# A change to a kernel

A Trainium2 kernel in raw Bass. Each change is traced through the code before it is run; then its result is given, and at the end why.

## The inputs

From the reference program:

~~~python
kernel_name = 'mk_macaron_d1_jaxref_r4_b3d023'
~~~

The reference program's inputs, by name, type and shape:

~~~text
L0_attn_x: float32 [2, 4096, 256]
L0_attn_Wk: float32 [256, 256]
L0_attn_bk: float32 [256]
L0_attn_Wv: float32 [256, 256]
L0_attn_bv: float32 [256]
L0_attn_ln_g: float32 [256]
L0_attn_ln_b: float32 [256]
L0_attn_Wo: float32 [256, 256]
L0_attn_bo: float32 [256]
L0_ffn_W_r: float32 [256, 256]
L0_ffn_W_k: float32 [256, 256]
L0_ffn_W_v: float32 [256, 256]
L0_ffn_mu_r: float32 [256]
L0_ffn_mu_k: float32 [256]
~~~

## The kernel

This version passes the check below. Parts that the changes do not touch are left out, as marked.

~~~python
from contextlib import ExitStack
import concourse.bass as bass
from concourse import mybir
F32 = mybir.dt.float32
F32R = mybir.dt.float32r
BF16 = mybir.dt.bfloat16
I32 = mybir.dt.int32
ALU = mybir.AluOpType
ACT = mybir.ActivationFunctionType
P = 128
LN_EPS = 1e-5
NORM_EPS = 1e-12
STAT = 6
def need(engine, semaphore, count):
    if isinstance(count, int) and count <= 0:
        return
    engine.wait_ge(semaphore, count)
def rounds(engine, n, before, peel, body):
    def has(done, left):
        return lambda b, d: b + d >= -2 * done and b + d < 2 * (left + 1)
# ... lines 21 to 33 left out
    return bass.AP(tensor=first.tensor, offset=first.offset,
                   ap=[list(first.ap[0]), [(c - a) * n, 2], [(b - a) * n, 2], [1, n]])
def at(j, b, d):
    return j + (b + d) // 2, (b + d) % 2
def macaron(nc, x, w_kv, w_o, w_r, w_k, w_v, columns, out):
    B, L, D = x.shape
    FC = D // P
    NT = L // P
    Q = D // 4
    CT = 4
    CW = CT * P
    NJ = NT // CT
    NP = NT // 2
    NS = B * NJ
    MS = B * NP
    assert B == 2 and D == 2 * P and L % CW == 0
    with ExitStack() as ctx:
        def sb(name, shape, dt=F32):
            return ctx.enter_context(nc.sbuf_tensor(name, shape, dt))
        def sem(name):
            return ctx.enter_context(nc.semaphore(name))
        res = sb("res", [P, B * NT * D])
        wkv = sb("wkv", [P, FC, 2 * D])
        wo = sb("wo", [P, FC, D])
        wffn = sb("wffn", [P, 3, FC, D])
        wffn_hi = sb("wffn_hi", [P, 2, FC, D], F32R)
        wffn_lo = sb("wffn_lo", [P, 2, FC, D], F32R)
        cols = sb("cols", [P, 7 * FC])
        lng, lnb = (cols[:, i * FC:(i + 1) * FC] for i in (2, 3))
        cols_less_one = sb("cols_less_one", [P, 2 * FC])
        mur_less_one, muk_less_one = (cols_less_one[:, i * FC:(i + 1) * FC] for i in range(2))
        bias = cols[:, 4 * FC:]
        bias_rest = sb("bias_rest", [P, 3 * FC])
        bias_part = sb("bias_part", [P, 2, 3 * FC], BF16)
        bias_lines = sb("bias_lines", [P, 3 * FC, P])
        bias3 = sb("bias3", [P, 3 * D], BF16)
        ones = sb("ones", [P, P], BF16)
# ... lines 71 to 76 stand in the diff
        minus_half = sb("minus_half", [P, CT])
        minus_one = sb("minus_one", [P, CT])
        eps_tile = sb("eps_tile", [P, CT])
        least = sb("least", [P, 1])
        minus_least = sb("minus_least", [P, 1])
# ... lines 82 to 88 left out
        xn = sb("xn", [P, 2, CT, D])
# ... lines 90 to 99 left out
        gating_buffers = sb("gating_buffers", [P, 2, CT * D])
        gate, gated = (gating_buffers[:, i, :].rearrange("p (t n) -> p t n", n=D) for i in range(2))
        x_st = sb("x_st", [P, CT, STAT])
        x_mv = sb("x_mv", [P, CT, 2])
        x_moments = sb("x_moments", [P, B, NT, 2])
        x_var = sb("x_var", [P, B, NT])
        x_std = sb("x_std", [P, B, NT])
        x_rstd = sb("x_rstd", [P, B, NT])
        x_shift = sb("x_shift", [P, B, NT])
# ... lines 109 to 121 stand in the diff
        kinv = sb("kinv", [P, 2, Q])
        khat = sb("khat", [P, 2, 2, D])
        bprod = xn[:, :, :, :].rearrange("p i t (c n) -> p i (t c) n", n=Q)
        rprod = gating_buffers[:, :, :].rearrange("p i (c n) -> p i c n", n=Q)
        bhalf = sb("bhalf", [P, 2, 2, D])
        rhalf = sb("rhalf", [P, 2, 2, D])
        bound = kact[:, :, :].rearrange("p b (t n) -> p b t n", n=D)
        ret = sb("ret", [P, 2, 2, D])
        normed = sb("normed", [P, 2, D])
        normedT = sb("normedT", [P, FC, 2 * P])
        bank = [ctx.enter_context(nc.psum_tensor(f"bank{i}", [P, 2, 512], F32)) for i in range(4)]
        k_ps, v_ps = bank[1][:, :, :], bank[3][:, :, :]
        transpose_banks, receptance_banks = ([bank[i][:, :, :], bank[2 - i][:, :, :]] for i in (0, 2))
        v_flat = v_ps.rearrange("p h n -> p (h n)")
        v_tok = v_ps.rearrange("p h (t n) -> p (h t) n", n=D)
        t_bank = bank[0][:, 0, :].rearrange("p (f t) -> p f t", f=FC)
        o_bank = bank[0][:, 1, :].rearrange("p (t n) -> p t n", t=2)
        keys = bank[1][:, 0, :].rearrange("p (t n) -> p t n", t=2)
        rt_bank = bank[1][:, 1, :].rearrange("p (f t) -> p f t", f=FC)
        values = [bank[2][:, b, :].rearrange("p (t n) -> p t n", t=2) for b in range(2)]
        memory = [bank[3][:, b, 0:D] for b in range(2)]
        def tiles(tile, n):
            return res[:, bass.ds(tile * D, n * D)].rearrange("p (t n) -> p t n", n=D)
        def rows(dram, b, j, n):
            return dram[b, bass.ds(j * (n * P), n * P), :].rearrange("(t p) n -> p t n", p=P)
        consts_in = sem("consts_in")
        wo_in = sem("wo_in")
        wkv_in = sem("wkv_in")
        consts_pool = sem("consts_pool")
        setup = sem("setup")
        lnb_folded = sem("lnb_folded")
        bias_lines_ready = sem("bias_lines_ready")
# ... lines 154 to 159 stand in the diff
        x_in = [sem(f"x_in{b}") for b in range(2)]
        x_out = [sem(f"x_out{b}") for b in range(2)]
        FFN_SEMS = ["st_done", "stats_done", "var_done", "rstd_done", "shift_done", "xn_done", "T_done", "carry_done", "xnT_done",
# ... lines 163 to 169 stand in the diff
        def for_tiles(name):
            return [sem(f"m_{name}{i}_done") for i in range(2)]
        bprod_done, bhalf_done, bound_done = for_tiles("bprod"), for_tiles("bhalf"), for_tiles("bound")
        rprod_done, rhalf_done, ret_done = for_tiles("rprod"), for_tiles("rhalf"), for_tiles("ret")
        upto_done, after_done = for_tiles("upto"), for_tiles("after")
        def x_ready(engine, stage, b, j):
            if stage == 0:
# ... lines 177 to 185 left out
        def bind_halves(engine, j, b, i):
            s = 2 * j + b
            engine.wait_ge(bprod_done[i], s + 1)
            need(engine, bound_done[i], s)
            p = bprod[:, i, :, :]
            engine.tensor_tensor(quarters(bhalf[:, i, 0, :]), picked(p, BIND_PLUS), picked(p, BIND_MINUS), ALU.subtract)
            engine.tensor_tensor(quarters(bhalf[:, i, 1, :]), picked(p, BIND_REST[0]), picked(p, BIND_REST[1]),
                                 ALU.add).then_inc(bhalf_done[i], 1)
        def bind_total(engine, j, b, i):
# ... lines 195 to 197 left out
            engine.tensor_tensor(bound[:, b, i, :], bhalf[:, i, 0, :], bhalf[:, i, 1, :], ALU.add).then_inc(bound_done[i], 1)
# ... lines 199 to 201 left out
        def ret_halves(engine, j, b, i):
# ... lines 203 to 207 left out
            engine.tensor_tensor(quarters(rhalf[:, i, 1, :]), picked(p, RET_REST[0]), picked(p, RET_REST[1]),
                                 ALU.add).then_inc(rhalf_done[i], 1)
        def ret_total(engine, j, b, i):
# ... lines 211 to 213 left out
            engine.tensor_tensor(ret[:, b, i, :], rhalf[:, i, 0, :], rhalf[:, i, 1, :], ALU.add).then_inc(ret_done[i], 1)
        def key_low(engine, ops, e, j, b):
            s = 2 * j + b
            engine.wait_ge(e["xkhi_done"], s + 1)
            ops.tensor_tensor(xk_lo[:, :, :], xk[:, :, :], xk_hi[:, :, :].bitcast(F32),
                              ALU.subtract).then_inc(e["xklo_done"], 1)
        @block.sync
        def _(sp):
# ... lines 222 to 228 left out
            sp.dma_start(wo[:, :, :], w_o.rearrange("(f p) n -> p f n", p=P)).then_inc(wo_in, 16)
            w_kv_rows = w_kv.rearrange("(f p) n -> p f n", p=P)
            sp.dma_start(wkv[:, :, 0:2 * Q], w_kv_rows[:, :, 0:2 * Q]).then_inc(wkv_in, 16)
            sp.dma_start(wkv[:, :, 2 * Q:3 * Q], w_kv_rows[:, :, 3 * Q:4 * Q]).then_inc(wkv_in, 16)
            sp.dma_start(wkv[:, :, 3 * Q:4 * Q], w_kv_rows[:, :, 2 * Q:3 * Q]).then_inc(wkv_in, 16)
            sp.dma_start(wkv[:, :, D:], w_kv_rows[:, :, D:]).then_inc(wkv_in, 16)
# ... lines 235 to 250 left out
            sp.wait_ge(x_out[0], 16 * NJ)
            sp.wait_ge(x_out[1], 16 * (NJ + 1))
        @block.vector
        def _(dve):
# ... lines 255 to 260 left out
            def split_weights_high():
                dve.wait_ge(consts_in, 16 * 4)
                nc.vector.tensor_scalar(cols_less_one[:, :], cols[:, 0:2 * FC], -1.0, None, ALU.add)
                nc.vector.tensor_scalar(wffn[:, 2, :, :], wffn[:, 2, :, :], 0.5, None, ALU.mult)
                own(nc.vector.tensor_copy(wffn_hi[:, :, :, :], wffn[:, 0:2, :, :]))
            def split_weights_low(first, end):
                nc.vector.tensor_tensor(wffn_lo[:, first:end, :, :], wffn[:, first:end, :, :],
                                        wffn_hi[:, first:end, :, :].bitcast(F32), ALU.subtract).then_inc(weights_ready, 1)
            def prepare_memory():
                dve.wait_ge(lnb_folded, 1)
                own(nc.vector.tensor_tensor(bias[:, 2 * FC:], v_ps[:, 0, 0:FC], bias[:, 2 * FC:], ALU.add))
                own(nc.vector.tensor_copy(bias_part[:, 0, :], bias))
                nc.vector.tensor_copy(bias_lines[:, :, 0], bias_part[:, 0, :])
                own(nc.vector.tensor_tensor(bias_rest[:, :], bias, bias_part[:, 0, :], ALU.subtract))
                own(nc.vector.tensor_copy(bias_part[:, 1, :], bias_rest[:, :]))
                nc.vector.tensor_copy(bias_lines[:, :, 32], bias_part[:, 1, :])
# ... lines 277 to 284 stand in the diff
                r_tok = receptance_banks[stage].rearrange("p h (t n) -> p (h t) n", n=D)
                def stats(j, b):
                    x_ready(dve, stage, b, j)
                    t = tiles(b * NT + j * CT, CT)
                    for i in range(CT):
                        last = nc.vector.bn_stats(st[:, b, i, :], t[:, i, :])
                    last.then_inc(e["st_done"], 1)
                def aggregate(j, b):
                    for i in range(CT):
                        last = nc.vector.bn_aggr(mv[:, b, i, :], st[:, b, i, :])
                    last.then_inc(e["stats_done"], 1)
                def difference(j, b):
                    s = 2 * j + b
                    dve.wait_ge(e["xnT_done"], s + 1)
                    need(dve, e["xr_done"], FC * s)
                    nc.vector.tensor_tensor(diff[:, :, :], xT_ps, xnT[:, b, :, 0:CW], ALU.subtract).then_inc(e["diff_done"], 1)
                def mix(j, b, f, dst, mu_less_one, read, done):
                    s = 2 * j + b
                    dve.wait_ge(e["diff_done"], s + 1)
                    for semaphore, each in read:
                        need(dve, e[semaphore], each * s)
                    nc.vector.scalar_tensor_tensor(dst[:, f, :], diff[:, f, :], mu_less_one[:, f:f + 1], xT_ps[:, f, :],
                                                   ALU.mult, ALU.add).then_inc(e[done], 1)
                def square(j, b, o):
                    s = 2 * j + b
                    dve.wait_ge(e["relu_done"], 2 * s + o + 1)
                    need(dve, e["v_done"], 2 * s)
                    nc.vector.tensor_tensor(kact[:, o, :], relu_k[:, o, :], k_ps[:, o, :], ALU.mult).then_inc(e["kact_done"], 1)
                def gating(j, b):
# ... lines 314 to 316 left out
                    need(dve, e["res_done"], s)
                    nc.vector.tensor_tensor(gated, v_tok, gate, ALU.mult).then_inc(e["gated_done"], 1)
# ... lines 319 to 322 left out
                def own_wait(s):
                    need(dve, e["shift_done"], s - 1)
                    dve.wait_ge(e["st_done"], s + 1)
# ... lines 326 to 330 left out
                def memory_stats(j, b):
                    s = 2 * j + b
                    dve.wait_ge(e["res_done"], s + 1)
                    t = tiles(b * NT + j * CT, CT)
                    for i in range(CT):
# ... lines 336 to 347 stand in the diff
                    mix_key(0, 0, 1)
                    meanwhile()
                    mix_receptance(0, 0, 0)
                    mix_receptance(0, 0, 1)
                    key_low(dve, nc.vector, e, 0, 0)
                def body(j, has):
                    for b in range(2):
                        nj, nb = at(j, b, 1)
                        mixing = has(b, 1)
                        first = not has(b, -1)
                        if has(b, -1):
                            gating(*at(j, b, -1))
# ... lines 360 to 372 left out
                        if stage == 0 and has(b, -1):
                            memory_stats(*at(j, b, -1))
                def steps():
# ... lines 376 to 378 left out
                def last_blocks():
                    dve.wait_ge(e["gate_done"], NS)
                    dve.wait_ge(e["res_done"], NS - 1)
                    for h in range(2):
                        span = slice(h * CT // 2, (h + 1) * CT // 2)
                        dve.wait_ge(e["v_done"], 2 * (NS - 1) + h + 1)
                        nc.vector.tensor_tensor(gated[:, span, :], v_tok[:, span, :], gate[:, span, :],
                                                ALU.mult).then_inc(e["gated_done"], 1)
                        dve.wait_ge(e["gated_done"], NS + h)
                        t = tiles(2 * NT - CT + h * CT // 2, CT // 2)
                        nc.vector.tensor_tensor(t, t, gated[:, span, :], ALU.add).then_inc(last_done, 1)
                return stats_of, memory_stats, first_mix, steps, last_gating, last_blocks
            def mem():
                def x_variance(n, first, end):
                    dve.wait_ge(m["x_moments_done"], 2 * (end // CT))
                    nc.vector.tensor_scalar(x_var[:, :, first:end], x_moments[:, :, first:end, 1], LN_EPS, None,
                                            ALU.add).then_inc(m["x_var_done"], 1)
                def x_scales(n, first, end):
                    dve.wait_ge(m["x_std_done"], n + 1)
                    nc.vector.reciprocal(x_rstd[:, :, first:end], x_std[:, :, first:end]).then_inc(m["x_rstd_done"], 1)
                    dve.wait_ge(m["x_rstd_done"], n + 1)
                    nc.vector.tensor_scalar(x_gain[:, :, first:end], x_rstd[:, :, first:end], 1.0, None, ALU.add)
                    nc.vector.scalar_tensor_tensor(x_shift[:, :, first:end], x_moments[:, :, first:end, 0], -1.0,
                                                   x_rstd[:, :, first:end], ALU.mult, ALU.mult).then_inc(m["x_scales_done"], 1)
                def ln_stats(j, b):
                    s = 2 * j + b
                    need(dve, m["normed_done"], s - 1)
                    for i in range(2):
                        dve.wait_ge(ret_done[i], s + 1)
                        nc.vector.bn_stats(n_st[:, b, i, :], ret[:, b, i, :]).then_inc(m["st_done"], 1)
                def ln_moments(j, b):
                    s = 2 * j + b
# ... lines 411 to 427 stand in the diff
                def key_sum(j, b):
# ... lines 429 to 436 stand in the diff
                    need(dve, m["khat_done"], s)
                    nc.vector.reciprocal(kinv[:, :, :], knorm[:, :, :]).then_inc(m["kinv_done"], 1)
                def key_unit(j, b):
                    s = 2 * j + b
                    dve.wait_ge(m["kinv_done"], s + 1)
                    dve.wait_ge(m["ksq_done"], s + 1)
                    need(dve, rprod_done[1], s - 1)
                    nc.vector.tensor_tensor(khat[:, b, :, :].rearrange("p t (c n) -> p t c n", n=Q),
                                            keys.rearrange("p t (c n) -> p t c n", n=Q),
                                            kinv[:, :, :].unsqueeze(2).to_broadcast([P, 2, 4, Q]), ALU.mult).then_inc(m["khat_done"], 1)
                def all_products(dst, b, i, of, done):
                    nc.vector.tensor_tensor(
                        dst[:, i, :, :].rearrange("p (a b) n -> p a b n", a=4),
                        of.rearrange("p (a n) -> p a n", n=Q).unsqueeze(2).to_broadcast([P, 4, 4, Q]),
                        khat[:, b, i, :].rearrange("p (b n) -> p b n", n=Q).unsqueeze(1).to_broadcast([P, 4, 4, Q]),
                        ALU.mult).then_inc(done, 1)
                def bind(j, b, i):
# ... lines 454 to 456 left out
                    need(dve, bound_done[i], s)
                    all_products(bprod, b, i, values[b][:, i, :], bprod_done[i])
                def retrieve(j, b, i):
                    s = 2 * j + b
                    need(dve, ret_done[i], s)
# ... lines 462 to 472 left out
                def store_x(j, b):
# ... lines 474 to 477 left out
                    nc.vector.tensor_tensor(t, o_bank, t, ALU.add).then_inc(m["x_done"], 1)
                def body(j, has, start_last):
                    for b in range(2):
                        behind = has(b, -1)
                        if not has(b, 1):
                            start_last()
                        if has(b, 1):
                            key_unit(*at(j, b, 1))
                            bind(*at(j, b, 1), 0)
                        retrieve(j, b, 0)
                        if behind:
                            ln_stats(*at(j, b, -1))
                        if has(b, 1):
                            bind(*at(j, b, 1), 1)
                        if behind:
                            own_stats(*at(j, b, -1))
# ... lines 494 to 508 stand in the diff
                    rounds(dve, NP, 2, 2, lambda j, has: body(j, has, start_last))
                def last_layernorm():
                    store_x(NP - 2, 1)
# ... lines 512 to 520 stand in the diff
                return x_variance, x_scales, first_bind, steps, last_layernorm, last_store
            stats_of, memory_stats, first_mix, ffn_steps, last_gating, _ = ffn(0)
            x_variance, x_scales, first_bind, mem_steps, last_layernorm, last_store = mem()
            nc.vector.memset(ones[:, :], 1.0)
            stats_of(0, 0)
            split_weights_high()
            split_weights_low(0, 1)
            stats_of(0, 1)
# ... lines 529 to 534 stand in the diff
            x_scales(0, 0, NT - CT)
            memory_stats(NJ - 1, 1)
            x_variance(1, NT - CT, NT)
            first_bind()
            x_scales(1, NT - CT, NT)
            stats_of, _, first_mix, ffn_steps, _, last_blocks = ffn(1)
# ... lines 541 to 547 left out
            ffn_steps()
            last_blocks()
        @block.scalar
        def _(act):
            tables = 0
            def load_table(function):
                nonlocal tables
                need(act, table_loaded, tables)
                nc.scalar.activation(spare_act[:, :], eps_tile[:, 0:1], function).then_inc(table_loaded, 1)
                tables += 1
            def ffn(stage):
                e = ffn_sems[stage]
                xT_ps = transpose_banks[stage]
                r_tok = receptance_banks[stage].rearrange("p h (t n) -> p (h t) n", n=D)
                def evict_xT(j, b, first):
                    s = 2 * j + b
                    act.wait_ge(e["T_done"], s + 1)
                    need(act, e["diff_done"], s - 1)
                    if not first:
                        nc.scalar.copy(xnT[:, b, :, 0:1], xnT[:, b, :, CW:CW + 1]).then_inc(e["carry_done"], 1)
                        act.wait_ge(e["carry_done"], s - 1)
                    nc.scalar.copy(xnT[:, b, :, 1:CW + 1], xT_ps).then_inc(e["xnT_done"], 1)
                def normalize(j, b):
                    s = 2 * j + b
                    act.wait_ge(e["shift_done"], s + 1)
                    need(act, e["T_done"], s - 1)
                    t = tiles(b * NT + j * CT, CT)
                    for i in range(CT):
                        last = nc.scalar.activation(xn[:, b, i, :], t[:, i, :], ACT.Identity, bias=shift[:, b, i:i + 1],
                                                    scale=rstd[:, b, i:i + 1])
                    last.then_inc(e["xn_done"], 1)
                def key_high(j, b):
                    s = 2 * j + b
                    act.wait_ge(e["xk_done"], FC * (s + 1))
                    need(act, e["k_done"], 2 * s)
                    nc.scalar.copy(xk_hi[:, :, :], xk[:, :, :]).then_inc(e["xkhi_done"], 1)
                def receptance_high(j, b):
                    s = 2 * j + b
                    act.wait_ge(e["xr_done"], FC * (s + 1))
                    need(act, e["r_done"], s)
                    nc.scalar.copy(xr_hi[:, :, :], xr[:, :, :]).then_inc(e["xrhi_done"], 1)
                def relu(j, b, o):
                    s = 2 * j + b
# ... lines 591 to 596 stand in the diff
                    need(act, e["gated_done"], s)
                    nc.scalar.activation(gate, r_tok, ACT.Sigmoid).then_inc(e["gate_done"], 1)
                def first_block(before_key, after_key):
                    evict_xT(0, 0, True)
                    normalize(0, 1)
# ... lines 602 to 606 left out
                    if stage == 1:
                        load_table(ACT.Sigmoid)
                def body(j, has):
                    for b in range(2):
# ... lines 611 to 616 stand in the diff
                            normalize(1, 0)
                        if has(b, 1):
                            key_high(*at(j, b, 1))
                            receptance_high(*at(j, b, 1))
                        sigmoid(j, b)
                        if has(b, 2):
# ... lines 623 to 636 stand in the diff
                    t = tiles(b * NT + j * 2, 2)
                    for i in range(2):
                        last = nc.scalar.activation(m_xn[:, i, :], t[:, i, :], ACT.Identity, bias=x_shift[:, b, bass.ds(j * 2 + i, 1)],
                                                    scale=x_rstd[:, b, bass.ds(j * 2 + i, 1)])
                    last.then_inc(m["xn_done"], 1)
                def add_normalized(j, b):
                    t = tiles(b * NT + j * 2, 2)
                    for i in range(2):
                        last = nc.scalar.activation(t[:, i, :], t[:, i, :], ACT.Identity, bias=x_shift[:, b, bass.ds(j * 2 + i, 1)],
                                                    scale=x_gain[:, b, bass.ds(j * 2 + i, 1)])
                    last.then_inc(m["res_done"], 1)
                def evict_xT(j, b):
                    s = 2 * j + b
                    act.wait_ge(m["T_done"], s + 1)
                    need(act, m["V_done"], s)
                    nc.scalar.copy(m_xnT[:, :, :], t_bank).then_inc(m["xnT_done"], 1)
                def key_square(j, b):
# ... lines 654 to 660 stand in the diff
                    nc.scalar.activation(above[:, :, :], ksum[:, :, :], ACT.Relu, bias=minus_least[:, :]).then_inc(m["above_done"], 1)
                    act.wait_ge(m["above_done"], s + 1)
                    need(act, m["kinv_done"], s)
# ... lines 664 to 674 stand in the diff
                    act.wait_ge(m["nT_done"], s + 1)
# ... lines 676 to 681 stand in the diff
                    normalize(0, 0)
# ... lines 683 to 688 stand in the diff
                    add_normalized(0, 1)
                    key_square(0, 1)
                    key_norm(0, 1)
                    normalize(1, 0)
                    x_std_of(1, NT - CT, NT)
                    act.wait_ge(m["x_scales_done"], 2)
                def body(j, has):
                    for b in range(2):
                        ahead, behind = has(b, 2), has(b, -2)
                        if behind:
                            ret_normalize(j - 1, b)
                        if ahead:
                            evict_xT(j + 1, b)
                        if behind:
# ... lines 703 to 706 left out
                        if has(b, -1):
                            std(*at(j, b, -1))
                        if ahead:
                            key_norm(j + 1, b)
                        if has(b, 3):
                            normalize(*at(j, b, 3))
                def steps():
                    rounds(act, NP, 2, 2, body)
                def last_but_one():
                    evict_nT(NP - 1, 0)
                def last_layernorm():
                    std(NP - 1, 1)
                    ret_normalize(NP - 1, 1)
                    evict_nT(NP - 1, 1)
# ... lines 721 to 727 stand in the diff
            act.wait_ge(bias_rows_ready, 1)
            nc.scalar.copy(bias3[:, 0:2 * Q], v_flat[:, 0:2 * Q])
            nc.scalar.copy(bias3[:, 2 * Q:3 * Q], v_flat[:, 3 * Q:4 * Q])
            nc.scalar.copy(bias3[:, 3 * Q:4 * Q], v_flat[:, 2 * Q:3 * Q])
            nc.scalar.copy(bias3[:, D:], v_flat[:, D:3 * D]).then_inc(bias_rows_ready, 1)
# ... lines 733 to 739 stand in the diff
            first_block(last_but_one, last_layernorm)
            ffn_steps()
        @block.gpsimd
        def _(pool):
            def prepare():
# ... lines 745 to 750 stand in the diff
                nc.gpsimd.memset(minus_half[:, :], -0.5)
                nc.gpsimd.memset(minus_one[:, :], -1.0)
                nc.gpsimd.memset(eps_tile[:, :], LN_EPS)
                nc.gpsimd.memset(least[:, :], NORM_EPS ** 2)
                nc.gpsimd.memset(minus_least[:, :], -NORM_EPS ** 2)
                nc.gpsimd.iota(pos[:, :], pattern=[[P, NT]], base=1, channel_multiplier=1).then_inc(consts_pool, 1)
# ... lines 757 to 764 left out
            def ffn(stage):
                e = ffn_sems[stage]
                xT_ps = transpose_banks[stage]
                r_tok = receptance_banks[stage].rearrange("p h (t n) -> p (h t) n", n=D)
                def inverse_std(j, b):
                    s = 2 * j + b
                    pool.wait_ge(e["stats_done"], s + 1)
                    need(pool, e["xn_done"], s - 1)
                    nc.gpsimd.tensor_tensor(minus_mean[:, b, :], mv[:, b, :, 0], minus_one[:, :], ALU.mult)
                    nc.gpsimd.tensor_tensor(rstd[:, b, :], mv[:, b, :, 1], eps_tile[:, :], ALU.add).then_inc(e["var_done"], 1)
                    pool.wait_ge(e["var_done"], s + 1)
                    nc.gpsimd.tensor_tensor(rstd[:, b, :], rstd[:, b, :], minus_half[:, :], ALU.pow).then_inc(e["rstd_done"], 1)
                    pool.wait_ge(e["rstd_done"], s + 1)
                    nc.gpsimd.tensor_tensor(shift[:, b, :], minus_mean[:, b, :], rstd[:, b, :], ALU.mult).then_inc(e["shift_done"], 1)
                def receptance_low(j, b):
                    s = 2 * j + b
                    pool.wait_ge(e["xrhi_done"], s + 1)
                    nc.gpsimd.tensor_tensor(xr_lo[:, :, :], xr[:, :, :], xr_hi[:, :, :].bitcast(F32),
                                            ALU.subtract).then_inc(e["xrlo_done"], 1)
                def residual(j, b):
                    s = 2 * j + b
                    pool.wait_ge(e["gated_done"], s + 1)
                    t = tiles(b * NT + j * CT, CT)
                    nc.gpsimd.tensor_tensor(t, t, gated, ALU.add).then_inc(e["res_done"], 1)
                def first_block():
                    receptance_low(0, 0)
                    inverse_std(1, 0)
                def body(j, has):
                    for b in range(2):
                        if has(b, 3):
                            inverse_std(*at(j, b, 3))
                        if has(b, -1):
                            residual(*at(j, b, -1))
                        if has(b, 1):
                            key_low(pool, nc.gpsimd, e, *at(j, b, 1))
                            receptance_low(*at(j, b, 1))
                def steps():
                    rounds(pool, NJ, 1, 2, body)
                    if stage == 0:
                        residual(NJ - 1, 1)
                return inverse_std, first_block, steps
            def mem():
# ... lines 807 to 810 left out
                def body(j, has):
                    for b in range(2):
                        if has(b, -1):
                            ret_sum(nc.gpsimd, *at(j, b, -1), 1)
                        if has(b, 1):
                            bind_sum(nc.gpsimd, *at(j, b, 1), 0)
                        ret_sum(nc.gpsimd, j, b, 0)
                        if has(b, 1):
                            bind_sum(nc.gpsimd, *at(j, b, 1), 1)
                rounds(pool, NP, 2, 2, body)
            inverse_std, first_block, ffn_steps = ffn(0)
            inverse_std(0, 0)
            inverse_std(0, 1)
            first_block()
            ffn_steps()
            mem()
            inverse_std, first_block, ffn_steps = ffn(1)
            inverse_std(0, 0)
            inverse_std(0, 1)
            ret_sum(nc.gpsimd, NP - 1, 1, 1)
            first_block()
            ffn_steps()
        @block.tensor
        def _(pe):
            def fold_bias():
                pe.wait_ge(consts_in, 16 * 4)
                pe.wait_ge(wo_in, 16)
                for o in range(FC):
                    for f in range(FC):
                        last = nc.tensor.matmul(v_ps[:, 0, o:o + 1], wo[:, f, o * P:(o + 1) * P], lnb[:, f:f + 1],
# ... lines 841 to 846 stand in the diff
                last.then_inc(bias_rows_ready, 1)
            def parts(out_ap, high, low, f_high, f_low):
                n = 3 * FC
                k = 0
                for f in range(FC):
                    for w, v in ((high, f_high), (low, f_high), (high, f_low)):
                        last = nc.tensor.matmul(out_ap, w(f), v(f), start=k == 0, stop=k == n - 1)
                        k += 1
                return last
            def ffn(stage):
                e = ffn_sems[stage]
                xT_ps = transpose_banks[stage]
                r_tok = receptance_banks[stage].rearrange("p h (t n) -> p (h t) n", n=D)
                def transposes(j, b):
                    s = 2 * j + b
                    pe.wait_ge(e["xn_done"], s + 1)
                    need(pe, e["xnT_done"], s)
                    need(pe, e["xr_done"], FC * s)
                    for f in range(FC):
                        for i in range(CT):
                            last = nc.tensor.transpose(xT_ps[:, f, i * P:(i + 1) * P], xn[:, b, i, f * P:(f + 1) * P], ident[:, :])
                    last.then_inc(e["T_done"], 1)
                def key(j, b):
                    s = 2 * j + b
                    pe.wait_ge(e["xklo_done"], s + 1)
                    need(pe, e["kact_done"], 2 * s)
# ... lines 873 to 876 left out
                def by_token(dst, x, w, first=0, end=CT):
                    for i in range(first, end):
                        for f in range(FC):
                            last = nc.tensor.matmul(dst[:, i, :], x[:, f, i * P:(i + 1) * P], wffn[:, w, f, :],
                                                    start=f == 0, stop=f == FC - 1)
                    return last
                def receptance(j, b):
                    s = 2 * j + b
                    pe.wait_ge(e["xrlo_done"], s + 1)
                    need(pe, e["gate_done"], s)
                    for i in range(CT):
                        last = parts(r_tok[:, i, :],
                                     lambda f: xr_hi[:, f, i * P:(i + 1) * P], lambda f: xr_lo[:, f, i * P:(i + 1) * P],
                                     lambda f: wffn_hi[:, 1, f, :], lambda f: wffn_lo[:, 1, f, :])
                    last.then_inc(e["r_done"], 1)
                def value(j, b):
                    s = 2 * j + b
                    pe.wait_ge(e["kact_done"], 2 * s + 2)
                    need(pe, e["gated_done"], s)
                    by_token(v_tok, kact, 2, 0, CT // 2).then_inc(e["v_done"], 1)
                    by_token(v_tok, kact, 2, CT // 2, CT).then_inc(e["v_done"], 1)
                def body(j, has):
                    for b in range(2):
                        first = not has(b, -1)
                        key(j, b)
                        if stage == 0 and first:
                            pe.wait_ge(weights_ready, 2)
                        if stage == 1 and first:
                            pe.wait_ge(m["x_done"], MS)
# ... lines 906 to 911 stand in the diff
                def steps():
                    rounds(pe, NJ, 1, 2, body)
                return transposes, steps
            def mem(ffn_transposes):
                def transposes(j, b):
                    s = 2 * j + b
                    pe.wait_ge(m["xn_done"], s + 1)
                    need(pe, m["xnT_done"], s)
                    for f in range(FC):
                        for i in range(2):
                            last = nc.tensor.transpose(t_bank[:, f, i * P:(i + 1) * P], m_xn[:, i, f * P:(f + 1) * P], ident[:, :])
                    last.then_inc(m["T_done"], 1)
                def project(dst, col, done):
                    for i in range(2):
                        for f in range(FC):
                            nc.tensor.matmul(dst[:, i, :], m_xnT[:, f, i * P:(i + 1) * P], wkv[:, f, col:col + D],
                                             start=f == 0, stop=False)
                        last = nc.tensor.matmul(dst[:, i, :], ones[:, :], bias3[:, col:col + D], start=False, stop=True)
                    last.then_inc(done, 1)
                def project_keys(j, b):
                    s = 2 * j + b
                    pe.wait_ge(m["xnT_done"], s + 1)
                    need(pe, m["khat_done"], s)
                    project(keys, 0, m["K_done"])
                def project_values(j, b):
                    s = 2 * j + b
                    need(pe, bprod_done[1], s - 1)
# ... lines 939 to 949 left out
                def ret_transposes(j, b):
                    s = 2 * j + b
                    pe.wait_ge(m["normed_done"], s + 1)
                    need(pe, m["normedT_done"], s)
                    for f in range(FC):
                        for i in range(2):
                            last = nc.tensor.transpose(rt_bank[:, f, i * P:(i + 1) * P], normed[:, i, f * P:(f + 1) * P], ident[:, :])
                    last.then_inc(m["nT_done"], 1)
                def output(j, b):
                    s = 2 * j + b
                    pe.wait_ge(m["normedT_done"], s + 1)
                    need(pe, m["x_done"], s)
                    for i in range(2):
                        for f in range(FC):
                            nc.tensor.matmul(o_bank[:, i, :], normedT[:, f, i * P:(i + 1) * P], wo[:, f, :],
                                             start=f == 0, stop=False)
# ... lines 966 to 972 stand in the diff
                    project_keys(0, b)
                    if b == 0:
                        pe.wait_ge(ffn_sems[0]["gate_done"], NS)
                    project_values(0, b)
# ... lines 977 to 979 left out
                def body(j, has):
                    for b in range(2):
                        sum_upto(j, b, 0)
                        if has(b, -1):
                            sum_after(*at(j, b, -1), 1)
# ... lines 985 to 1004 left out
            transposes, ffn_steps = ffn(0)
# ... lines 1006 to 1012 left out
            transposes, ffn_steps = ffn(1)
# ... lines 1014 to 1043 left out
~~~

## The check

Each version is built for the chip and then run in the instruction-level simulator with its race detector on. The run must end, and the outputs must be finite and agree with the reference within bounds. A version can fail by a data race, a semaphore race, a deadlock, NaN or inf, wrong values, a read of memory that it has not written, or a refusal by the build. The simulator fills memory that was never written with NaN and refuses most reads of bytes that still belong to an earlier tile.

## Change 1, to the kernel above

~~~diff
--- before.py
+++ after.py
@@ -71,6 +71,7 @@
         ident = sb("ident", [P, P])
         upto = sb("upto", [P, P])
         after = sb("after", [P, P])
+        mean_of = sb("mean_of", [P, P])
         zeros = sb("zeros", [P, D])
         pos = sb("pos", [P, NT], I32)
         eps_pos = sb("eps_pos", [P, NT])
@@ -109,13 +110,11 @@
         x_gain = sb("x_gain", [P, B, NT])
         n_st = sb("n_st", [P, 2, 2, STAT])
         n_mv = sb("n_mv", [P, 2, 2, 2])
-        n_var = sb("n_var", [P, 2, 2])
         n_std = sb("n_std", [P, 2, 2])
         n_rstd = sb("n_rstd", [P, 2, 2])
-        n_shift = sb("n_shift", [P, 2, 2])
         m_xn = sb("m_xn", [P, 2, D])
         m_xnT = sb("m_xnT", [P, FC, 2 * P])
-        ksq = sb("ksq", [P, 2, D])
+        ksq = sb("ksq", [P, 2, Q, 4])
         ksum = sb("ksum", [P, 2, Q])
         above = sb("above", [P, 2, Q])
         knorm = sb("knorm", [P, 2, Q])
@@ -154,6 +153,7 @@
         bias_rows_ready = sem("bias_rows_ready")
         weights_ready = sem("weights_ready")
         mem_ready = sem("mem_ready")
+        wo_scaled = sem("wo_scaled")
         shift_zeroed = sem("shift_zeroed")
         table_loaded = sem("table_loaded")
         last_done = sem("last_done")
@@ -163,7 +163,7 @@
                     "diff_done", "xk_done", "xkhi_done", "xklo_done", "xr_done", "xrhi_done", "xrlo_done", "k_done",
                     "relu_done", "kact_done", "r_done", "gate_done", "v_done", "gated_done", "res_done"]
         ffn_sems = [{n: sem(f"f{i}_{n}") for n in FFN_SEMS} for i in range(2)]
-        MEM_SEMS = ["x_st_done", "x_mv_done", "x_moments_done", "x_var_done", "x_std_done", "x_rstd_done", "x_scales_done", "st_done", "mv_done", "var_done", "std_done", "rstd_done", "scales_done", "xn_done", "T_done", "xnT_done",
+        MEM_SEMS = ["x_st_done", "x_mv_done", "x_moments_done", "x_var_done", "x_std_done", "x_rstd_done", "x_scales_done", "st_done", "mv_done", "std_done", "rstd_done", "xn_done", "T_done", "xnT_done",
                     "res_done", "K_done", "V_done", "ksq_done", "ksum_done", "above_done", "knorm_done",
                     "kinv_done", "khat_done", "normed_done", "nT_done", "normedT_done", "O_done", "x_done"]
         m = {n: sem(f"m_{n}") for n in MEM_SEMS}
@@ -277,8 +277,12 @@
                 nc.vector.tensor_tensor(bias_lines[:, :, 64], bias_rest[:, :], bias_part[:, 1, :],
                                         ALU.subtract).then_inc(bias_lines_ready, 1)
                 for f in range(FC):
-                    nc.vector.tensor_scalar(wo[:, f, :], wo[:, f, :], lng[:, f:f + 1], None, ALU.mult)
-                nc.vector.tensor_scalar(eps_pos[:, :], pos[:, :], LN_EPS, None, ALU.mult).then_inc(mem_ready, 1)
+                    nc.vector.tensor_scalar(wo[:, f, :], wo[:, f, :], lng[:, f:f + 1], None, ALU.mult).then_inc(wo_scaled, 1)
+                nc.vector.tensor_scalar(eps_pos[:, :], pos[:, :], LN_EPS, None, ALU.mult)
+            def centre_output_weights():
+                dve.wait_ge(bias_rows_ready, 2)
+                for f in range(FC):
+                    nc.vector.tensor_tensor(wo[:, f, :], wo[:, f, :], v_flat[:, 3 * D:4 * D], ALU.subtract).then_inc(mem_ready, 1)
             def ffn(stage):
                 e = ffn_sems[stage]
                 xT_ps = transpose_banks[stage]
@@ -336,12 +340,11 @@
                         last = nc.vector.bn_stats(x_st[:, i, :], t[:, i, :])
                     last.then_inc(m["x_st_done"], 1)
                     dve.wait_ge(m["x_st_done"], s + 1)
+                    need(dve, m["x_moments_done"], s)
                     nc.vector.memset(spare[:, :], 0.0)
                     for i in range(CT):
                         last = nc.vector.bn_aggr(x_mv[:, i, :], x_st[:, i, :])
                     last.then_inc(m["x_mv_done"], 1)
-                    dve.wait_ge(m["x_mv_done"], s + 1)
-                    nc.vector.tensor_copy(x_moments[:, b, bass.ds(j * CT, CT), :], x_mv[:, :, :]).then_inc(m["x_moments_done"], 1)
                 def first_mix(meanwhile):
                     difference(0, 0)
                     mix_key(0, 0, 0)
@@ -411,17 +414,9 @@
                     for i in range(2):
                         last = nc.vector.bn_aggr(n_mv[:, b, i, :], n_st[:, b, i, :])
                     last.then_inc(m["mv_done"], 1)
-                def ln_variance(j, b):
-                    dve.wait_ge(m["mv_done"], 2 * j + b + 1)
-                    nc.vector.tensor_tensor(n_var[:, b, :], n_mv[:, b, :, 1], eps_pos[:, bass.ds(j * 2, 2)],
-                                            ALU.add).then_inc(m["var_done"], 1)
                 def ln_inverse(j, b):
                     dve.wait_ge(m["std_done"], 2 * j + b + 1)
                     nc.vector.reciprocal(n_rstd[:, b, :], n_std[:, b, :]).then_inc(m["rstd_done"], 1)
-                def ln_scales(j, b):
-                    dve.wait_ge(m["rstd_done"], 2 * j + b + 1)
-                    nc.vector.scalar_tensor_tensor(n_shift[:, b, :], n_mv[:, b, :, 0], -1.0, n_rstd[:, b, :],
-                                                   ALU.mult, ALU.mult).then_inc(m["scales_done"], 1)
                 def own_stats(j, b):
                     dve.wait_ge(m["st_done"], 2 * (2 * j + b) + 2)
                     nc.vector.memset(spare[:, :], 0.0)
@@ -429,8 +424,7 @@
                     s = 2 * j + b
                     dve.wait_ge(m["ksq_done"], s + 1)
                     need(dve, m["above_done"], s)
-                    nc.vector.tensor_reduce(ksum[:, :, :], ksq[:, :, :].rearrange("p t (c n) -> p t n c", n=Q),
-                                            mybir.AxisListType.X, ALU.add).then_inc(m["ksum_done"], 1)
+                    nc.vector.tensor_reduce(ksum[:, :, :], ksq[:, :, :, :], mybir.AxisListType.X, ALU.add).then_inc(m["ksum_done"], 1)
                 def key_inverse(j, b):
                     s = 2 * j + b
                     dve.wait_ge(m["knorm_done"], s + 1)
@@ -494,15 +488,11 @@
                             ln_moments(*at(j, b, -1))
                         if has(b, 2):
                             key_sum(j + 1, b)
-                        if behind:
-                            ln_variance(*at(j, b, -1))
                         if has(b, -3):
                             store_x(*at(j, b, -3))
                         if behind:
                             ln_inverse(*at(j, b, -1))
                         retrieve(j, b, 1)
-                        if behind:
-                            ln_scales(*at(j, b, -1))
                         if has(b, 2):
                             key_inverse(j + 1, b)
                 def steps(start_last):
@@ -512,9 +502,7 @@
                     ln_stats(NP - 1, 1)
                     own_stats(NP - 1, 1)
                     ln_moments(NP - 1, 1)
-                    ln_variance(NP - 1, 1)
                     ln_inverse(NP - 1, 1)
-                    ln_scales(NP - 1, 1)
                     store_x(NP - 1, 0)
                 def last_store():
                     store_x(NP - 1, 1)
@@ -529,6 +517,7 @@
             first_mix(prepare_memory)
             split_weights_low(1, 2)
             stats_of(1, 0)
+            centre_output_weights()
             ffn_steps()
             x_variance(0, 0, NT - CT)
             last_gating()
@@ -591,6 +580,10 @@
                     act.wait_ge(e["k_done"], 2 * s + o + 1)
                     need(act, e["kact_done"], 2 * s)
                     nc.scalar.activation(relu_k[:, o, :], k_ps[:, o, :], ACT.Relu).then_inc(e["relu_done"], 1)
+                def keep_moments(j, b):
+                    s = 2 * j + b
+                    act.wait_ge(m["x_mv_done"], s + 1)
+                    nc.scalar.copy(x_moments[:, b, bass.ds(j * CT, CT), :], x_mv[:, :, :]).then_inc(m["x_moments_done"], 1)
                 def sigmoid(j, b):
                     s = 2 * j + b
                     act.wait_ge(e["r_done"], s + 1)
@@ -611,6 +604,8 @@
                         first = not has(b, -1)
                         if has(b, 2) and not first:
                             normalize(j + 1, b)
+                        if stage == 0 and has(b, -2):
+                            keep_moments(j - 1, b)
                         relu(j, b, 0)
                         relu(j, b, 1)
                         if first:
@@ -623,14 +618,17 @@
                             evict_xT(j + 1, b, False)
                 def steps():
                     rounds(act, NJ, 1, 2, body)
-                return normalize, first_block, steps
+                return normalize, keep_moments, first_block, steps
             def mem():
                 def x_std_of(n, first, end):
                     act.wait_ge(m["x_var_done"], n + 1)
                     nc.scalar.activation(x_std[:, :, first:end], x_var[:, :, first:end], ACT.Sqrt).then_inc(m["x_std_done"], 1)
                 def std(j, b):
-                    act.wait_ge(m["var_done"], 2 * j + b + 1)
-                    nc.scalar.activation(n_std[:, b, :], n_var[:, b, :], ACT.Sqrt).then_inc(m["std_done"], 1)
+                    act.wait_ge(m["mv_done"], 2 * j + b + 1)
+                    for i in range(2):
+                        last = nc.scalar.activation(n_std[:, b, i:i + 1], n_mv[:, b, i, 1:2], ACT.Sqrt,
+                                                    bias=eps_pos[:, bass.ds(j * 2 + i, 1)])
+                    last.then_inc(m["std_done"], 1)
                 def normalize(j, b):
                     s = 2 * j + b
                     need(act, m["T_done"], s)
@@ -654,7 +652,8 @@
                     s = 2 * j + b
                     act.wait_ge(m["K_done"], s + 1)
                     need(act, m["ksum_done"], s)
-                    nc.scalar.activation(ksq[:, :, :], keys, ACT.Square).then_inc(m["ksq_done"], 1)
+                    nc.scalar.activation(ksq[:, :, :, :].rearrange("p t n c -> p t c n"), keys.rearrange("p t (c n) -> p t c n", n=Q),
+                                         ACT.Square).then_inc(m["ksq_done"], 1)
                 def key_norm(j, b):
                     s = 2 * j + b
                     act.wait_ge(m["ksum_done"], s + 1)
@@ -664,11 +663,10 @@
                     nc.scalar.activation(knorm[:, :, :], above[:, :, :], ACT.Sqrt, bias=least[:, :]).then_inc(m["knorm_done"], 1)
                 def ret_normalize(j, b):
                     s = 2 * j + b
-                    act.wait_ge(m["scales_done"], s + 1)
+                    act.wait_ge(m["rstd_done"], s + 1)
                     need(act, m["nT_done"], s)
                     for i in range(2):
-                        last = nc.scalar.activation(normed[:, i, :], ret[:, b, i, :], ACT.Identity, bias=n_shift[:, b, i:i + 1],
-                                                    scale=n_rstd[:, b, i:i + 1])
+                        last = nc.scalar.activation(normed[:, i, :], ret[:, b, i, :], ACT.Identity, scale=n_rstd[:, b, i:i + 1])
                     last.then_inc(m["normed_done"], 1)
                 def evict_nT(j, b):
                     s = 2 * j + b
@@ -676,6 +674,7 @@
                     need(act, m["O_done"], s)
                     nc.scalar.copy(normedT[:, :, :], rt_bank).then_inc(m["normedT_done"], 1)
                 def first_keys():
+                    keep_moments(NJ - 1, 0)
                     load_table(ACT.Sqrt)
                     x_std_of(0, 0, NT - CT)
                     act.wait_ge(m["x_scales_done"], 1)
@@ -683,6 +682,7 @@
                     evict_xT(0, 0)
                     add_normalized(0, 0)
                     normalize(0, 1)
+                    keep_moments(NJ - 1, 1)
                     key_square(0, 0)
                     evict_xT(0, 1)
                     key_norm(0, 0)
@@ -721,7 +721,7 @@
                 return first_keys, ret_normalize, steps, last_but_one, last_layernorm
             act.wait_ge(consts_pool, POOL_CONSTS)
             load_table(ACT.Sigmoid)
-            normalize, first_block, ffn_steps = ffn(0)
+            normalize, keep_moments, first_block, ffn_steps = ffn(0)
             first_keys, ret_normalize, mem_steps, last_but_one, last_layernorm = mem()
             normalize(0, 0)
             first_block(lambda: None, lambda: None)
@@ -733,7 +733,7 @@
             ffn_steps()
             first_keys()
             mem_steps()
-            normalize, first_block, ffn_steps = ffn(1)
+            normalize, _, first_block, ffn_steps = ffn(1)
             normalize(0, 0)
             ret_normalize(NP - 1, 0)
             act.wait_ge(shift_zeroed, 1)
@@ -745,6 +745,7 @@
                 nc.gpsimd.memset(ident[:, :], 0.0)
                 nc.gpsimd.memset(upto[:, :], 1.0)
                 nc.gpsimd.memset(after[:, :], 1.0)
+                nc.gpsimd.memset(mean_of[:, :], 1.0 / D)
                 nc.gpsimd.memset(zeros[:, :], 0.0)
                 nc.gpsimd.memset(bias_lines[:, :, :], 0.0)
                 nc.gpsimd.memset(xnT[:, :, :, 0:1], 0.0)
@@ -841,6 +842,9 @@
                                                 start=f == 0, stop=f == FC - 1)
                 last.then_inc(lnb_folded, 1)
             def bias_rows():
+                pe.wait_ge(wo_scaled, FC)
+                for f in range(FC):
+                    nc.tensor.matmul(v_flat[:, 3 * D:4 * D], mean_of[:, :], wo[:, f, :], start=f == 0, stop=f == FC - 1)
                 pe.wait_ge(bias_lines_ready, 1)
                 for c in range(3 * FC):
                     last = nc.tensor.transpose(v_flat[:, c * P:(c + 1) * P], bias_lines[:, c, :], ident[:, :])
@@ -906,6 +910,7 @@
                         receptance(j, b)
                         if stage == 0 and first:
                             pe.wait_ge(bias_rows_ready, 2)
+                            pe.wait_ge(mem_ready, FC)
                         value(j, b)
                         if has(b, 2):
                             transposes(j + 1, b)
@@ -966,7 +971,7 @@
                         last = nc.tensor.matmul(o_bank[:, i, :], ones[:, :], bias3[:, 2 * D:], start=False, stop=True)
                     last.then_inc(m["O_done"], 1)
                 pe.wait_ge(wkv_in, 16 * 4)
-                pe.wait_ge(mem_ready, 1)
+                pe.wait_ge(mem_ready, FC)
                 pe.wait_ge(ffn_sems[0]["kact_done"], FC * NS)
                 for b in range(2):
                     transposes(0, b)
~~~

### Trace

1. Hunks in order.
- `mean_of` [P,P] F32 is added in SBUF (512 bytes per partition).
- `n_var` and `n_shift` go, and `ksq` becomes [P,2,Q,4].
- `wo_scaled` is added; `var_done` and `scales_done` are dropped.
- DVE: the `wo` scaling increments `wo_scaled`, `eps_pos` loses its increment, and `centre_output_weights` subtracts `v_flat[:, 3D:4D]` from `wo` and raises `mem_ready` to FC.
- `memory_stats` drops its `x_mv_done` wait and its copy, and gains `need(x_moments_done, s)`.
- `ln_variance` and `ln_scales` go; `key_sum` reads the new layout.
- ACT: `keep_moments` is added; `std` uses `eps_pos` as bias; `key_square` writes permuted; `ret_normalize` has no bias.
- Pool: a memset of `mean_of`.
- PE: a mean matmul in `bias_rows`, and `mem_ready` waits of FC.

2. Algebra. D=256, FC=2. The matmul gives out[m,n] = sum over p,f of wo[p,f,n]/256, the column mean on every partition. Subtracting it from `wo` makes r·ret @ W' = r·(ret − mean) @ W, because sum(ret) = D·mean. Scaling by `lng` comes first (`wo_scaled` ≥ 2), and `fold_bias` read the raw `wo` before that, held by `dve.wait_ge(lnb_folded, 1)`. The dropped `n_shift` is exactly what centring replaces.

3. PSUM placement. `v_flat[:, 768:1024]` is columns 256..511 of the second bank of `bank[3]`. Do the six transposes disturb it? They cover columns 0..767. c=4 and c=5 share the 2 KiB bank, but a first matmul clears only written-bits, not data, as the Trainium skill's PSUM page states, and the mean group is already closed. The mean survives.

4. Order around the mean. PE reads `wo` after `wo_scaled` 2. PE then increments `bias_rows_ready` to 1 at the last transpose, and ACT copies columns 0..767 and raises it to 2. DVE waits for 2, so PE's read of `wo` and ACT's reads of the shared bank both precede the DVE read and in-place write. DVE's own read-after-write on `wo` is also carried by this chain: scaled, `wo_scaled`, PE, ACT, DVE. PE's `value(0,0)` overwrites the bank only after `mem_ready` 2. The DVE instruction has one PSUM input, and its output is SBUF fp32, so it is legal.

5. Does the new DVE wait deadlock the start? It sits before DVE's `ffn_steps()`. ACT reaches the copies after `first_block`, whose printed parts need `T_done` 1 and `shift_done` 2. The names on both sides suggest the key and receptance copies for block 0, fed by `first_mix`, but lines 602-606 are left out. PE's new wait on `wo_scaled` is fed by DVE instructions directly after the `bias_lines_ready` increment, before any new DVE wait. PE lines 1006-1012, which place `bias_rows`, are left out as well. Nothing printed makes ACT or PE need DVE's steps before this point: block 1's `normalize(0,1)` uses statistics issued earlier, and `normalize(1,0)` is in the body.

6. `mean_of` is written before Pool's iota, which increments `consts_pool`, alongside `ident`. PE must already have `ident` for transposes; its wait is in omitted lines. The memset stands next to that of `ident`, so whatever covers `ident` covers it.

7. `x_mv` ring of one. At step k (k=2j+b), DVE runs `memory_stats` for block k−1 and needs `x_moments_done` ≥ k−1. ACT at step k runs `keep_moments` for block k−2 and needs `x_mv_done` ≥ k−1.
- k=1: block 0, need 0, skipped.
- k=2: ACT waits for 1 (from DVE step 1) and makes `x_moments_done` 1; DVE needs 1.
- Middle k: DVE's end of step k−1 needs ACT's start of step k−1, and ACT's start of step k needs DVE's end of step k−1. These alternate without a cycle. ACT's preceding `normalize` of block k+2 needs Pool's work from step k−1.
- Peeled rounds: with done=1, `has(b,-2)` tests b−2 ≥ −2, true; at done=0 it is false.

8. Tail. ACT's steps keep blocks 0..NS−3, count NS−2, which `x_variance(0,...)` wants: 2(NJ−1). `first_keys` keeps NS−2 first, needing `x_mv_done` NS−1, issued in DVE's last step. DVE's `x_scales(0)` needs `x_std_done` 1, produced next. ACT goes on through `normalize(0,1)` using `x_scales_done` 1 and PE's `T_done` 1, then waits for `x_mv_done` NS. DVE issues that in `memory_stats(NJ-1,1)`, with need NS−1 already met. ACT's count becomes NS, and `x_variance(1,...)` passes. `key_square(0,0)` follows, and `first_bind` comes after that `x_variance`. No cycle.

9. The removed `x_mv_done` wait also ordered `bn_aggr`'s read of `x_st` before the next `bn_stats` write. Is that write-after-read open? The next `memory_stats` first waits `res_done` s+1. Pool gives this after `gated_done` s+1, from a DVE gating issued after the earlier `bn_aggr` on the FIFO engine. In the tail, `last_gating()` stands between the two. The chain orders them.

10. Layernorm buffers. `n_mv[:, b]` is read by ACT `std(s)`; the next write of that slot is s+2, after DVE's `ln_inverse(s)` waited `std_done` s+1. The same wait covers `n_st`. `n_rstd[:, b]` is rewritten at s+2 after `ln_stats` needed `normed_done` s+1, so `ret_normalize(s)` has read it. ACT rewrites `n_std` for block k−1 at step k, having waited `rstd_done` for block k−3 a step earlier. `ret` is complete before `rstd_done`, through both `ret_done` waits.

11. `eps_pos` now crosses from DVE to ACT without its own increment. Its write precedes `mem_ready` and every `mv_done` increment on DVE; ACT waits `mv_done`. The largest index is 2(NP−1)+1 = NT−1, in range. sqrt(var + eps·pos) equals the old value. The omitted bias in `ret_normalize` takes the default, as the calls in `relu` and `sigmoid` do.

12. `ksq`. Output `p t c n` has steps (256, 1, 4) and counts (2, 4, 64); the input view has the same counts. `tensor_reduce` over the last dimension of [P,2,Q,4] sums the four c values. Both sides agree, and `need(ksum_done, s)` guards rewriting.

13. Names and space. `keep_moments` inside `mem()` resolves to the enclosing `_` scope; the stage 1 unpack leaves it bound to stage 0. Semaphores fall by one, and SBUF grows by about 480 bytes per partition; the total cannot be formed.

14. Weighing. No step leads to a fault. The riskiest new access is DVE's in-place centring of `wo` against PE's read and ACT's bank copies, which `dve.wait_ge(bias_rows_ready, 2)` closes. The one-deep `x_mv` handoff comes next, closed by `need(dve, m["x_moments_done"], s)`. The remaining doubt is the hidden start order on ACT and PE. The forecast is that the version passes.

Verdict before the run: it passes the check (chance of passing: 87 in 100).

### Result

The version passed the check. It also gave the right result on a Trainium2 chip.

## Why change 1 passed

A near version failed with a data race:

~~~text
PsumBankConflict: PSUM bank conflict (core 0): Activation READ(bank3) and the earlier DVE READ(bank3) both use PSUM bank 7, partitions 0-31, and nothing orders them: the earlier instruction is DVE instruction #42 and engine Activation is only synchronized with DVE instructions through #38.
Prior Instruction I-214 : DVE TensorTensor out=[dt.float32@wo_set+256:[[512, 128], [1, 256]]] in=[dt.float32@wo_set+256:[[512, 128], [1, 256]], dt.float32@bank3_set+768:[[1024, 128], [1, 256]]] op=AluOpType.subtract  update:S[mem_ready]++1
[cut]
~~~

From that version to this one:

~~~diff
--- before.py
+++ after.py
@@ -155,5 +155,4 @@
         mem_ready = sem("mem_ready")
         wo_scaled = sem("wo_scaled")
-        wo_mean = sem("wo_mean")
         shift_zeroed = sem("shift_zeroed")
         table_loaded = sem("table_loaded")
@@ -282,5 +281,5 @@
                 nc.vector.tensor_scalar(eps_pos[:, :], pos[:, :], LN_EPS, None, ALU.mult)
             def centre_output_weights():
-                dve.wait_ge(wo_mean, 1)
+                dve.wait_ge(bias_rows_ready, 2)
                 for f in range(FC):
                     nc.vector.tensor_tensor(wo[:, f, :], wo[:, f, :], v_flat[:, 3 * D:4 * D], ALU.subtract).then_inc(mem_ready, 1)
@@ -518,6 +517,6 @@
             first_mix(prepare_memory)
             split_weights_low(1, 2)
+            stats_of(1, 0)
             centre_output_weights()
-            stats_of(1, 0)
             ffn_steps()
             x_variance(0, 0, NT - CT)
@@ -684,4 +683,5 @@
                     add_normalized(0, 0)
                     normalize(0, 1)
+                    keep_moments(NJ - 1, 1)
                     key_square(0, 0)
                     evict_xT(0, 1)
@@ -691,5 +691,4 @@
                     key_norm(0, 1)
                     normalize(1, 0)
-                    keep_moments(NJ - 1, 1)
                     x_std_of(1, NT - CT, NT)
                     act.wait_ge(m["x_scales_done"], 2)
@@ -844,12 +843,11 @@
                 last.then_inc(lnb_folded, 1)
             def bias_rows():
+                pe.wait_ge(wo_scaled, FC)
+                for f in range(FC):
+                    nc.tensor.matmul(v_flat[:, 3 * D:4 * D], mean_of[:, :], wo[:, f, :], start=f == 0, stop=f == FC - 1)
                 pe.wait_ge(bias_lines_ready, 1)
                 for c in range(3 * FC):
                     last = nc.tensor.transpose(v_flat[:, c * P:(c + 1) * P], bias_lines[:, c, :], ident[:, :])
                 last.then_inc(bias_rows_ready, 1)
-                pe.wait_ge(wo_scaled, FC)
-                for f in range(FC):
-                    last = nc.tensor.matmul(v_flat[:, 3 * D:4 * D], mean_of[:, :], wo[:, f, :], start=f == 0, stop=f == FC - 1)
-                last.then_inc(wo_mean, 1)
             def parts(out_ap, high, low, f_high, f_low):
                 n = 3 * FC
~~~

The likeliest break is the second half of `bank[3]`. `v_flat[:, 3 * D:4 * D]` is columns 768..1023. It shares a 2 KiB bank with columns 512..767, which ACT copies into `bias3[:, D:]`. The skill's PSUM page states the rule: two engines may not access one bank and quadrant at once, reads against reads included.

Here PE issues the mean matmuls before the six transposes, and the last transpose raises `bias_rows_ready` to 1. ACT waits for 1, and its last copy raises it to 2. DVE subtracts only after `dve.wait_ge(bias_rows_ready, 2)`, so PE's write, ACT's reads and DVE's reads come one after another. `pe.wait_ge(mem_ready, FC)` then holds `value` off the bank.

In the near version the mean came after the transposes and DVE waited on `wo_mean` alone. Nothing then ordered DVE's read against ACT's copies. The message names that: ACT READ(bank3) against the `wo` subtract reading `bank3_set+768`, both in PSUM bank 7, partitions 0-31. The exact ACT copy is cut from the message; likely it is the one from `v_flat[:, D:3 * D]`, the only copy that reaches columns 512..767.

The trace in hindsight. The forecast was right. Step 4 decided it: it names ACT's reads of the shared bank and places them before DVE's read through the count of 2. Step 3 gives the bank correctly, columns 256..511 of the second half. The recount holds elsewhere: `x_moments_done` reaches NS−2 before `x_variance(0, ...)`, one semaphore fewer, 512 − 32 = 480 bytes. Step 5 (start order of ACT and PE) and step 6 (the wait that covers `mean_of`) rested on left-out lines; the pass settles both for the checker, and the chip run gave the right result.

To carry over. When a new PSUM value is placed beside data that another engine still reads, check that the new reader waits for that engine's last access to the same bank, even if both only read disjoint columns.
